# A change to a kernel

A Trainium2 kernel in raw Bass. Each change is traced through the code before it is run; then its result is given, and at the end why.

## The inputs

From the reference program:

~~~python
kernel_name = 'mk_adaln_d2_jaxref_r8_86e89a'
~~~

The reference program's inputs, by name, type and shape:

~~~text
L0_attn_x: float32 [4, 512, 256]
L0_attn_lora_start_indices: int32 [4]
L0_attn_Wq: float32 [256, 256]
L0_attn_Aq: float32 [4, 16, 256]
L0_attn_Bq: float32 [4, 256, 16]
L0_attn_Wk: float32 [256, 256]
L0_attn_Ak: float32 [4, 16, 256]
L0_attn_Bk: float32 [4, 256, 16]
L0_attn_Wv: float32 [256, 256]
L0_attn_Av: float32 [4, 16, 256]
L0_attn_Bv: float32 [4, 256, 16]
L0_attn_Wo: float32 [256, 256]
L0_attn_Ao: float32 [4, 16, 256]
L0_attn_Bo: float32 [4, 256, 16]
L0_ffn_gate_w: float32 [16, 256]
L0_ffn_w_gate: float32 [16, 176, 256]
L0_ffn_w_up: float32 [16, 176, 256]
L0_ffn_w_down: float32 [16, 256, 176]
L0_c: float32 [4, 256]
L0_wmod: float32 [256, 1536]
L1_attn_mask: int32 [2, 1, 256]
L1_attn_in_proj_w: float32 [8512, 256]
L1_attn_conv_w: float32 [4352, 1, 4]
L1_attn_conv_b: float32 [4352]
L1_attn_A_log: float32 [64]
L1_attn_dt_bias: float32 [64]
L1_attn_D: float32 [64]
L1_attn_norm_w: float32 [4096]
L1_attn_out_proj_w: float32 [256, 4096]
L1_ffn_gate_w: float32 [256, 32]
L1_ffn_wg: float32 [32, 256, 96]
L1_ffn_wu: float32 [32, 256, 96]
L1_ffn_wd: float32 [32, 96, 256]
L1_ffn_sg: float32 [256, 192]
L1_ffn_su: float32 [256, 192]
L1_ffn_sd: float32 [192, 256]
L1_c: float32 [4, 256]
L1_wmod: float32 [256, 1536]
~~~

## The kernel

This version passes the check below. Parts that the changes do not touch are left out, as marked.

~~~python
from contextlib import ExitStack
import numpy as np
import concourse.bass as bass
from concourse import mybir
FP32 = mybir.dt.float32
F32R = mybir.dt.float32r
BF16 = mybir.dt.bfloat16
I32 = mybir.dt.int32
U32 = mybir.dt.uint32
ALU = mybir.AluOpType
ACT = mybir.ActivationFunctionType
AX = mybir.AxisListType
# ... lines 13 to 17 left out
TT = SEQ // P
# ... lines 19 to 54 left out
def program(nc, io, ctx, order):
# ... lines 56 to 62 left out
    bank = [ctx.enter_context(nc.psum_tensor(f"bank{i}", [P, 512], FP32)) for i in range(8)]
# ... lines 64 to 142 left out
    def norm_dve(v, b, layer, before=None, meanwhile=None, last=None):
# ... lines 144 to 394 left out
    s_otev, s_ohigh = sem("heads_out"), sem("heads_high")
# ... lines 396 to 510 left out
                if h + 1 < HEADS:
                    maximum(h + 1, 0)
                if h >= 1:
                    probs_out(h - 1, 2)
            probs_out(HEADS - 1, 0)
            probs_out(HEADS - 1, 2)
            v.together()
            for i in range(TT):
                src = bank[i][:, :].rearrange("p (h s) -> p h s", s=HV)
                e.wait_ge(o_pe, OUT_PE * b + i + 1)
                v.step(e.reciprocal(rsum[:, :, i:i + 1], src[:, :, DK:DK + 1]))
                e.tensor_tensor(on[:, i, :].rearrange("p (h s) -> p h s", s=DK), src[:, :, 0:DK],
                                rsum[:, :, i:i + 1].broadcast_to([P, HEADS, DK]), ALU.mult).then_inc(o_dve, 1)
            for half in range(2):
                for k in range(KD):
                    e.wait_ge(s_ohigh, 2 * KD * b + KD * half + k + 1)
                    last = e.tensor_tensor(hb_lo[:, k, half_of(half)], out_bank(half, k),
                                           hb_hi[:, k, half_of(half)].bitcast(FP32), ALU.subtract)
                last.then_inc(o_dve, 1)
            for half in range(2):
                e.wait_ge(o_pe, OUT_PE * b + TT + 2 + half + 1)
                for i in (2 * half, 2 * half + 1):
                    v.own.add(e.tensor_tensor(tail_tmp[:, i, :], token_major((bank[0], bank[1]), i),
                                              gates[:, 0, b, :], ALU.mult))
                e.wait_ge(s_dve, v.own.now())
                for i in (2 * half, 2 * half + 1):
                    xi = x[:, b * TT + i, :]
                    v.own.add(e.tensor_tensor(xi, xi, tail_tmp[:, i, :], ALU.add))
            e.wait_ge(s_dve, v.own.now())
        v.together()
    OUT_PE, OUT_DVE = TT + 2 + 2, TT + 2
    def half_of(half):
        return slice(half * SEQ // 2, (half + 1) * SEQ // 2)
    def out_bank(half, k):
        return bank[4 + KD * half + k][:, 0:SEQ // 2]
    def score_bank(h, u):
        return bank[7] if u == 0 and h % 2 else bank[u]
    def probs_ready(e, b, h, u):
        e.wait_ge(s_turn, b * (3 * HEADS) + 3 * h + u + 1)
        if h >= 8:
            e.wait_ge(s_pv, b * HEADS + 4 * ((h - 8) // 4) + max(k for k, _ in TUNITS[u]) + 1)
    ATTN_MEETS = NORM_MEETS + 1 + 1
    def attn_act(a):
        e = a.e
        hb_hi, hb_lo = mixer_rows[0]
        for b in range(GROUPS):
            def effective_high(n):
                for k in range(KD):
                    e.wait_ge(w_ba, 4 * b + KD * n + k + 1)
                    e.activation(we_hi[:, k, n * 512:(n + 1) * 512], bank[2 + 2 * k + n][:, :],
                                 ACT.Copy).then_inc(w_high, 1)
            norm_act(a, b, 0, lambda: effective_high(0), lambda: effective_high(1))
            def values(i):
                e.wait_ge(s_qkv, b * TT + i + 1)
                e.activation(vv[:, i, :, 0:DK], values_in(i), ACT.Copy).then_inc(s_vout, 1)
            values(0)
            for i in range(TT):
                if i + 1 < TT:
                    values(i + 1)
                e.wait_ge(s_tr, b * TT + i + 1)
                for n in range(2):
                    e.activation(qt[:, 4 * n:4 * n + 4, i * P:(i + 1) * P],
                                 bank[2 + n][:, :].rearrange("p (h t) -> p h t", h=4), ACT.Copy, scale=0.25)
                for n in range(2):
                    last = e.activation(kt[:, 4 * n:4 * n + 4, i * P:(i + 1) * P],
                                        bank[4 + n][:, :].rearrange("p (h t) -> p h t", h=4), ACT.Copy)
                last.then_inc(s_trout, 1)
            a.together()
            def exponentials(h, u):
                e.wait_ge(s_max, b * (3 * HEADS) + 3 * h + u + 1)
                for q, col in UNITS[u]:
                    w = P * (q + 1)
                    last = e.activation(pp[:, h % 2, QOFF[q]:QOFF[q] + w], score_bank(h, u)[:, col:col + w], ACT.Exp,
                                        bias=nmax[:, h, q:q + 1])
                last.then_inc(s_exp, 1)
            def probs_out(h):
                off, size = TOFF[1]
                probs_ready(e, b, h, 1)
                e.activation(pt[:, h % 8, off:off + size], bank[4][:, 0:size], ACT.Copy).then_inc(s_pt[1], 1)
            for h in range(HEADS):
# ... lines 591 to 598 stand in the diff
                exponentials(h, 2)
            probs_out(HEADS - 2)
            probs_out(HEADS - 1)
            for g in (2, 3):
                attn_out(e, b, g)
            a.together()
            for half in range(2):
                e.wait_ge(o_pe, OUT_PE * b + TT + half + 1)
                for k in range(KD):
                    e.activation(hb_hi[:, k, half_of(half)], out_bank(half, k), ACT.Copy).then_inc(s_ohigh, 1)
        a.together()
    def attn_out(e, b, g):
        e.wait_ge(s_pv, b * HEADS + 4 * g + 4)
        e.activation(ot[:, g, :], bank[6][:, :], ACT.Copy).then_inc(s_otev, 1)
    def attn_pe(t):
        e = t.e
        hb_hi, hb_lo = mixer_rows[0]
        for b in range(GROUPS):
            e.wait_ge(w_b, b + 1)
            for k in range(KD):
                for n in range(2):
                    for w in range(2):
                        e.matmul(bank[2 + 2 * k + n][:, w * D:(w + 1) * D], la[:, 2 * n + w, k * P:(k + 1) * P],
                                 lbm[:, 2 * n + w, :], start=(w == 0), stop=False, skip_group_check=True)
            def base(n):
                for k in range(KD):
                    e.matmul(bank[2 + 2 * k + n][:, :], ident[:, :], wt[:, k, n * 512:(n + 1) * 512],
                             start=False, stop=True, skip_group_check=True).then_inc(w_ba, 1)
            base(0)
            norm_pe(t, lambda: base(1))
            def project(i):
                tok = slice(i * P, (i + 1) * P)
                if i >= 2:
                    e.wait_ge(s_qkread, b * TT + i - 1)
                    e.wait_ge(s_vout, b * TT + i - 1)
                for dst, cols in ((bank[PROJ[i % 2]][:, :], slice(0, 512)),
                                  (bank[PROJ[i % 2] + 1][:, 0:D], slice(512, QKV))):
                    n = 0
                    for k in range(KD):
                        for l, r in ((hb_hi, we_hi), (hb_hi, we_lo), (hb_lo, we_hi)):
                            mm = e.matmul(dst, l[:, k, tok], r[:, k, cols], start=(n == 0), stop=(n == 3 * KD - 1))
                            n += 1
                mm.then_inc(s_qkv, 1)
            project(0)
            for i in range(TT):
                if i + 1 < TT:
                    project(i + 1)
                e.wait_ge(s_stack, b * TT + i + 1)
                if i:
                    e.wait_ge(s_trout, b * TT + i)
                for h in range(HEADS):
                    mm = e.transpose(bank[2 + h // 4][:, (h % 4) * P:(h % 4 + 1) * P],
                                     stack[:, 2 * h:2 * h + 2, :].rearrange("p a s -> p (a s)"), ident[:, :])
                mm.then_inc(s_tr, 1)
            t.together()
            def scores(h, u):
                if u == 0 and h >= 2:
                    e.wait_ge(s_exp, b * (3 * HEADS) + 3 * (h - 2) + 1)
                if u and h >= 1:
                    e.wait_ge(s_exp, b * (3 * HEADS) + 3 * (h - 1) + u + 1)
                rows = slice(SLOT * (h % 2), SLOT * (h % 2) + SLOT)
                for n, (q, col) in enumerate(UNITS[u]):
                    w = P * (q + 1)
                    e.matmul(score_bank(h, u)[:, col:col + w], qt[rows, h // 2, q * P:(q + 1) * P],
                             kt[rows, h // 2, 0:w], start=(n == 0), stop=False, skip_group_check=True)
                for q, col in UNITS[u]:
                    w = P * (q + 1)
                    last = e.matmul(score_bank(h, u)[:, col + w - P:col + w], ident_b[:, :], mask_a[:, :],
                                    start=False, stop=True, skip_group_check=True)
                last.then_inc(s_s, 1)
            def turned(g):
                e.wait_ge(s_exp, b * (3 * HEADS) + 3 * g + 3)
                for u, unit in enumerate(TUNITS):
                    if g >= 1:
                        e.wait_ge(s_pt[u], b * HEADS + g)
                    for k, col in unit:
                        for q in range(k, TT):
                            last = e.transpose(bank[3 + u][:, col + (q - k) * P:col + (q - k + 1) * P],
                                               pp[:, g % 2, QOFF[q] + k * P:QOFF[q] + (k + 1) * P], ident[:, :])
                    last.then_inc(s_turn, 1)
            def heads_of(g, k):
                e.wait_ge(s_pt[PART_OF[k]], b * HEADS + 4 * g + 4)
                if k == 0 and (g or b):
                    e.wait_ge(s_otev, b * 4 + g)
                for j in range(4):
                    last = e.matmul(bank[6][j * HV:(j + 1) * HV, k * P:SEQ], vv[:, k, 4 * g + j, :],
                                    pt[:, (4 * g + j) % 8, KOFF[k]:KOFF[k] + SEQ - k * P],
                                    start=(k == 0), stop=(k == TT - 1), skip_group_check=True)
                last.then_inc(s_pv, 1)
            scores(0, 0)
            for h in range(HEADS + 1):
                if h < HEADS:
                    scores(h, 1)
                    scores(h, 2)
                if h >= 1:
# ... lines 694 to 702 stand in the diff
            for i in range(TT):
                for g in range(4):
                    mm = e.transpose(bank[i][:, g * P:(g + 1) * P], ot[:, g, i * P:(i + 1) * P], ident[:, :])
                mm.then_inc(o_pe, 1)
            for half in range(2):
                for i in (2 * half, 2 * half + 1):
                    e.wait_ge(o_dve, OUT_DVE * b + i + 1)
                    for k in range(KD):
                        mm = e.transpose(out_bank(half, k)[:, i % 2 * P:(i % 2 + 1) * P], on[:, i, k * P:(k + 1) * P],
                                         ident[:, :])
                mm.then_inc(o_pe, 1)
            for half in range(2):
                e.wait_ge(o_dve, OUT_DVE * b + TT + half + 1)
                for i in (2 * half, 2 * half + 1):
                    n = 0
                    for k in range(KD):
                        for l, r in ((hb_hi, we_hi), (hb_lo, we_hi), (hb_hi, we_lo)):
                            mm = e.matmul(token_major((bank[0], bank[1]), i), l[:, k, i * P:(i + 1) * P],
                                          r[:, k, QKV:4 * D], start=(n == 0), stop=(n == 3 * KD - 1))
                            n += 1
                mm.then_inc(o_pe, 1)
        t.together()
    def attn_pool(g):
        e = g.e
        e.memset(blank[:, :, :], 0.0).then_inc(s_blanked, 1)
        e.wait_ge(s_nw, 32)
        e.wait_ge(s_blanked, 1)
        e.tensor_copy(blank[:, :, D + 1:D + 2].bitcast(I32), spare[:, 0:SPARE].unsqueeze(2)).then_inc(s_blanked, 1)
        for b in range(GROUPS):
            norm_pool(g)
            g.together()
            for f in range(b * PER_GROUP, (b + 1) * PER_GROUP):
                e.wait_ge(s_wraw, 32 * (f + 1))
                if f:
                    e.wait_ge(s_wkept, 16 * WKEPT * f)
                e.tensor_copy(w_hi[:, :], w_raw[:, 0:2 * D]).then_inc(s_whi, 1)
                e.tensor_scalar(w_out[:, :], w_raw[:, 2 * D:3 * D], nw[:, f:f + 1], None, ALU.mult)
                e.wait_ge(s_whi, f + 1)
                e.tensor_tensor(w_lo[:, :], w_raw[:, 0:2 * D], w_hi[:, :].bitcast(FP32),
                                ALU.subtract).then_inc(s_wlo, 1)
            g.together()
        g.together()
    xn_of = (xn, outs[:, 0:2, :].rearrange("p a (c d) -> p (a c) d", d=D))
    slot_f = sb("slot_f", [P, TOP1, NT])
    slot_u = sb("slot_u", [P, TOP1, NT], U32)
    tw = sb("tw", [P, NT, 8])
    ntile = sb("ntile", [P, E1])
    ended = sb("ended", [P, E1])
    began = sb("began", [P, E1])
    owner = sb("owner", [P, 1])
    te = sb("te", [1, P], I32)
    te_of_loads = sb("te_of_loads", [1, P], I32)
    flat_rows = lambda t: t.rearrange("p (i e) -> p i e", i=NT)
    reached = {"qkv_done_then_tile_turned": GROUPS * TT, "values_out_then_tile_turned_out": GROUPS * TT, "qk_read_then_yield": GROUPS * TT,
               "stack_ready_then_hidden": GROUPS * TT, "scores_done_then_gate_up": 3 * HEADS * GROUPS,
               "max_done_then_silu": 3 * HEADS * GROUPS, "probs_done_then_tanh": 3 * HEADS * GROUPS,
               "probs_turned_then_hidden_turned": 3 * HEADS * GROUPS, "pv_done_then_down": HEADS * GROUPS}
    class Signal:
        def __init__(self, name, total):
            self.sem, self.base = sem(name), reached.get(name, 0)
            reached[name] = self.base + total
        def __call__(self, n):
            return self.sem, self.base + n
    def signal(name, total):
        return Signal(name, total)
    def experts(layer):
        name = f"experts{layer}"
        NE, TOP, F, Q = ((E0, TOP0, I0, Q0), (E1, TOP1, I1, Q1))[layer]
        SH = (0, NT)[layer]
        UNITS_ALL = SH + Q
        FW = (I0, SHARED)[layer]
        CD = (2, 1)[layer]
        FP = (P, I1)[layer]
        LOADED, TURNED, YIELDED, HALF = 8, 3, 5, NT // 2
        gate = 2 * layer + 1
        gcols = slice(layer * E0, layer * E0 + NE)
        fixed, early, weights, late, sumsin = (ExitStack() for _ in range(5))
        ht = sb(name + "_ht", [P, KD, TOKENS], where=fixed)
        th = sb(name + "_th", [P, 2, FW], where=fixed)
        sg = sb(name + "_sg", [P, 2, FW], where=fixed)
# ... lines 783 to 827 left out
        after = {what: n + 1 for n, what in enumerate(steps_of)}
# ... lines 829 to 2649 left out
~~~

## The check

Each version is built for the chip and then run in the instruction-level simulator with its race detector on. The run must end, and the outputs must be finite and agree with the reference within bounds. A version can fail by a data race, a semaphore race, a deadlock, NaN or inf, wrong values, a read of memory that it has not written, or a refusal by the build. The simulator fills memory that was never written with NaN and refuses most reads of bytes that still belong to an earlier tile.

## Change 1, to the kernel above

~~~diff
--- before.py
+++ after.py
@@ -591,8 +591,8 @@
                 if h >= 2:
                     e.wait_ge(s_turn, b * (3 * HEADS) + 3 * (h - 1))
                 exponentials(h, 0)
-                if h >= 10 and h % 4 == 2:
-                    attn_out(e, b, (h - 10) // 4)
+                if h >= 7 and h % 4 == 3:
+                    attn_out(e, b, (h - 7) // 4)
                 if h >= 2:
                     probs_out(h - 2)
                 exponentials(h, 1)
@@ -694,9 +694,9 @@
                     turned(h - 1)
                 if h + 1 < HEADS:
                     scores(h + 1, 0)
-                if h >= 6:
-                    heads_of((h - 6) // 4, (h - 6) % 4)
-            heads_of(2, 3)
+                if h >= 6 and h % 4 == 2:
+                    for k in range(TT):
+                        heads_of((h - 6) // 4, k)
             for k in range(TT):
                 heads_of(3, k)
             t.together()
~~~

### Trace

1. The diff, hunk by hunk.
 - ACT loop of `attn_act`: `attn_out(e, b, (h - 10) // 4)` at `h >= 10 and h % 4 == 2` becomes `attn_out(e, b, (h - 7) // 4)` at `h >= 7 and h % 4 == 3`. It touches bank 6 (read), `ot[:, g, :]` (write), `s_pv` (wait) and `s_otev` (increment).
 - PE loop of `attn_pe`: one `heads_of` per trip becomes all k of a group at h = 6, 10, ..., and the trailing `heads_of(2, 3)` goes. It touches bank 6, `vv`, `pt`, `s_pt`, `s_otev` and `s_pv`.

2. Sizes. `project` and `values` run over TT token tiles. `ot` is read for four g, `heads_of` covers four heads per group, and the tail uses group 3, so HEADS = 16. The old PE schedule agrees: h = 6..16 gives 11 calls, (0,0) to (2,2), and then (2,3), so TT = 4.

3. PE trips after the change. h = 6 issues (0,0..3), h = 10 issues (1,0..3), h = 14 issues (2,0..3), and the tail issues (3,0..3). h = 16 has 16 % 4 = 0 and issues none. That is 16 calls in the same order as before, so `s_pv` still reaches 16 per b and each value names the same (g, k). The removed `heads_of(2, 3)` is covered at h = 14.

4. Does bunching k deadlock PE against ACT? At PE h = 6, `e.wait_ge(s_pt[PART_OF[k]], b * HEADS + 4 * g + 4)` needs 4, i.e. `probs_out(3)`. ACT does its part of it in trip 5, which needs `scores(5, 0)` (PE trip 4) and turned tiles up to head 3. PE's own `turned(5)` in trip 6 already waits `s_pt[u]` >= 5, which is stronger. ACT trip 7 calls `attn_out(0)`, waiting `s_pv` >= 4, supplied by PE trip 6; its preceding `exponentials(7, 0)` needs `scores(7, 0)`, issued in PE trip 6 before `heads_of`. No cycle.

5. Middle and last trips. PE h = 10 waits `s_otev` >= 1, given by ACT trip 7. PE h = 14 waits >= 2, given by ACT trip 11, which needs `s_pv` >= 8 from PE h = 10. ACT trip 15 waits `s_pv` >= 12 from PE h = 14, where ACT's part of `s_pt` >= 12 comes from ACT trip 13. The `pt` slot reuse in `probs_ready` waits `s_pv` for the group 8 heads back, which now arrives no later. The deadlock question closes here.

6. How many `attn_out` calls does ACT now make? Loop trips: h = 7 gives g = 0, h = 11 gives g = 1, h = 15 gives g = 2. The old condition fired at h = 10 and 14 only, giving g = 0 and 1. After the loop the unchanged lines read `for g in (2, 3): attn_out(e, b, g)`. The sequence is now 0, 1, 2, 2, 3: group 2 is evacuated twice, and `s_otev` rises by 5 per b instead of 4.

7. Is the second `attn_out(2)` ordered against PE's group 3? Its wait is `e.wait_ge(s_pv, b * HEADS + 4 * g + 4)`, 12 for b = 0, already met. It then reads `bank[6][:, :]`. On PE, `heads_of(3, 0)` waits `s_otev` >= `b * 4 + g` = 3, which the first `attn_out(2)` in trip 15 supplies, plus `s_pt` >= 16, given by `probs_out(15)`. Both waits concern work before the second read. Nothing makes PE wait for that read (increment 4), and nothing makes the read wait for `s_pv` 13 to 16. `a.together()` and `t.together()` come after both.

8. Consequence. PE matmuls write bank 6 with `start=(k == 0)` while ACT may read the same bank and quadrants. The Trainium skill's PSUM page states that a TensorE write and a ScalarE read on one bank and quadrant at once is a collision and must be semaphore guarded. Timing makes overlap likely: ACT issues the second copy right after `probs_out(15)`, the same event that releases at least part of `heads_of(3, ...)`. If the read comes late, `ot[:, 2, :]` also takes group 3's partial sums in place of group 2's result.

9. Later batches. If b = 1 runs, the count starts at 5. `heads_of(1, 0)` waits for 5, already met before `attn_out(0)` of that batch, so PE may overwrite bank 6 ahead of its evacuation. This is a second race of the same origin. `s_otev` is incremented only by ACT, in its queue order, so no mixed incrementers arise among the printed lines.

10. Weighing. The schedule is free of a deadlock, and operands and shapes are unchanged, so no build refusal is in view. The first fault met is the unordered pair in batch 0: ACT's repeated read of bank 6 against PE's `heads_of(3, k)` writes. It is unordered on every schedule, so the race detector should report it. Wrong values in `ot[:, 2, :]` rank behind it. The forecast is a data race on bank 6.

Verdict before the run: it fails with a data race (chance of passing: 3 in 100).

### Result

The version failed with a data race.

~~~text
PsumBankConflict: PSUM bank conflict (core 0): PE WRITE(bank6) and the earlier Activation READ(bank6) both use PSUM bank 6, partitions 0-31, and nothing orders them: the earlier instruction is Activation instruction #120 and engine PE is only synchronized with Activation instructions through #118.
Prior Instruction I-3344 : ACT Activation wait:S[pv_done_then_down]>=12 out=[dt.float32@outs_set+1024:[[2048, 128], [1, 512]]] in=[dt.float32@bank6_set:[[512, 128], [1, 512]], 0, 1, 0] func=ActivationFunctionType.Copy  update:S[heads_out]++1
Current Instruction I-21922 :  PE Matmult wait:S[heads_out]>=3 out=[dt.float32@bank6_set:[[512, 32], [1, 512]]] in=[dt.float32@pt_set+5120:[[10240, 128], [1, 512]], dt.float32@vv_set+384:[[2048, 128], [1, 32]]] start_tensor_calc=True stop_tensor_calc=False tile_size=(128, 32) tile_position=(0, 0) 
~~~

## Trying a fix

Steps 6 and 7 found it: Activation #120, waiting for `pv_done_then_down` >= 12, is the repeated `attn_out(2)`; the PE matmul waiting for `heads_out` >= 3 is `heads_of(3, 0)`, ordered only through #118. The tail must evacuate group 3 alone, restoring four increments per batch.

~~~diff
--- before.py
+++ after.py
@@ -600,6 +600,5 @@
             probs_out(HEADS - 2)
             probs_out(HEADS - 1)
-            for g in (2, 3):
-                attn_out(e, b, g)
+            attn_out(e, b, 3)
             a.together()
             for half in range(2):
~~~

ACT now evacuates groups 0, 1, 2 in trips 7, 11, 15 and group 3 in the tail, so `heads_of(g, 0)` waits for the read of the preceding group, and the next batch starts at a count of 4. PE's batches at trips 6, 10, 14 supply 4, 8, 12 before those reads. The remaining risk is a left-out line that depends on the old schedule, which seems small. Chance of passing: 94 in 100.

The patched version passed the check.

The pass confirms, in the simulator, that one copy per group removes the reported race; the patched version was not run on a chip. The patch cures the fault and gives up nothing of the change. Ending the loop's copies at h = 11 and keeping the tail for groups 2 and 3 is another place to mend, not run. The change's two hunks ran only together, so neither is proven alone.

## Why change 1 failed

The deciding rule comes from the code: `b * 4 + g` names the copies that PE must wait for only if each group increments `s_otev` exactly once per batch. A wait for at least 3 cannot cover a fourth increment. Before the change, the loop copied groups 0 and 1 and the tail 2 and 3, which kept that count.

A chip would be exposed too: the PSUM page of the Trainium skill makes a TensorE write together with a ScalarE read on one bank and quadrant an error with wrong data. How often the two would overlap was not measured.

The trace in hindsight. The forecast was right; steps 6 and 7 decided it.

Step 7's "`s_pt` >= 16, given by `probs_out(15)`" does not say which engine's copy that is for k = 0, since `PART_OF` is left out. PE was synchronized with Activation only through #118, so the releasing copy is likely Vector's `probs_out(HEADS - 1, 0)`. The finding does not depend on it.

The failing run settles the race of batch 0. Step 9 counts the increments rightly, but the second race it names is false. In PE trip 10, `turned(9)` comes before `heads_of(1, 0)` and waits on `s_exp` for `exponentials(9, 2)`. ACT issues that in trip 9, after `attn_out(e, b, 0)` in trip 7, and its queue is in order, so this wait covers the copy although the wait on `s_otev` is already met. What would recur in batch 1 is the race of the repeated `attn_out(e, b, 2)`. The patched version's pass also supports, for the simulator, the finding of steps 4 and 5 that there is no deadlock.

To carry over. When an evacuation moves earlier inside a loop, list every call of the loop and of its tail by group. Check that each group is copied once, or that a wait covers every extra copy before its bank is written again, and that each cumulative wait such as `b * 4 + g` still names the copy it is meant to cover.
